# A change to a kernel

A Trainium2 kernel in raw Bass. Each change is traced through the code before it is run; then its result is given, and at the end why.

## The inputs

From the reference program:

~~~python
kernel_name = 'mk_flamingo_gated_d2_seqx_r4_0a4cf0'
~~~

The reference program's inputs, by name, type and shape:

~~~text
x: float32 [2, 1024, 256]
ctx_1024: float32 [2, 77, 256]
mask_BxS2_bf0: bool [2, 77]
g_xattn: float32 [2]
g_ffn: float32 [2]
L0_xattn_Wq: float32 [256, 256]
L0_xattn_bq: float32 [256]
L0_xattn_Wk: float32 [256, 256]
L0_xattn_bk: float32 [256]
L0_xattn_Wv: float32 [256, 256]
L0_xattn_bv: float32 [256]
L0_ffn_w_gate: float32 [768, 256]
L0_ffn_w_up: float32 [768, 256]
L0_ffn_w_down: float32 [256, 768]
L1_xattn_Wq: float32 [256, 256]
L1_xattn_bq: float32 [256]
L1_xattn_Wk: float32 [256, 256]
L1_xattn_bk: float32 [256]
L1_xattn_Wv: float32 [256, 256]
L1_xattn_bv: float32 [256]
L1_xattn_Wo: float32 [256, 256]
L1_xattn_bo: float32 [256]
L1_xattn_logit_scale: float32 [16]
L1_xattn_bias_table: float32 [257, 16]
L1_ffn_w_red: float32 [256, 16]
L1_ffn_wg: float32 [8, 16]
L1_ffn_W1: float32 [8, 256, 512]
L1_ffn_b1: float32 [8, 512]
L1_ffn_W2: float32 [8, 512, 256]
L1_ffn_b2: float32 [8, 256]
~~~

## The kernel

This version passes the check below. Parts that the changes do not touch are left out, as marked.

~~~python
import numpy as np
import concourse.bass as bass
from concourse import mybir
from contextlib import ExitStack
F32 = mybir.dt.float32
BF16 = mybir.dt.bfloat16
I16 = mybir.dt.int16
I32 = mybir.dt.int32
U8 = mybir.dt.uint8
ALU = mybir.AluOpType
ACT = mybir.ActivationFunctionType
AX = mybir.AxisListType
ds = bass.ds
P = 128
NB, S, D = 2, 1024, 256
NT = NB * S // P
TB = S // P
KEYS = 77
CH = D // P
# ... lines 20 to 22 left out
HQK = HQ * KEYS
# ... lines 24 to 36 left out
NEAR = 2
EXT = NEAR * P + KEYS - 1
ROW = D + 2
NMR, RSTD = D, D + 1
KINDS = 5
WHERE = 2
EPS = 1e-5
MAGIC = 1.5 * 2.0 ** 23
U16 = 2.0 ** 16
QMAX = 32767.0
TINY = 1e-12
NEG = -(2.0 ** 126)
NOWHERE = 1 << 20
GATHERS = (1, 1, 2, 4, 4, 4, 4, 3)
AHEAD = 12
MX, MG, MZ, MU, MP = 1, 2, 3, 4, 5
CSC, K1, V1S, WRT_, WGT_, GMS = 1, 2, 3, 4, 5, 6
class Signals:
    def __init__(self, sem):
# ... lines 56 to 63 stand in the diff
        self.ld_ext = sem("ld_ext")
        self.ld_near = sem("ld_near")
        self.keepv_sb = sem("keepv_sb")
        self.ld_w = sem("ld_w")
        self.ld_b = sem("ld_b")
        self.ext_stored = sem("ext_stored")
        self.consts = sem("consts")
        self.pool_consts = sem("pool_consts")
        self.ctxT_ps = sem("ctxT_ps")
        self.ctxT_sb = sem("ctxT_sb")
        self.wq0T_ps = sem("wq0T_ps")
        self.wq0T_sb = sem("wq0T_sb")
        self.k0_ps = sem("k0_ps")
        self.k0_sb = sem("k0_sb")
        self.a0_ps = sem("a0_ps")
        self.a0_sb = sem("a0_sb")
        self.v0_ps = sem("v0_ps")
        self.v0_sb = sem("v0_sb")
        self.els_sb = sem("els_sb")
# ... lines 83 to 94 left out
        self.tg_sb = sem("tg_sb")
# ... lines 96 to 111 left out
        self.xT_ps = sem("xT_ps")
        self.xT_sb = sem("xT_sb")
# ... lines 114 to 197 left out
        self.dve_step = sem("dve_step")
# ... lines 199 to 202 left out
class Chain:
    def __init__(self, eng, sem):
        self.eng, self.sem, self.base, self.n = eng, sem, 0, 0
# ... lines 206 to 211 left out
    def enter(self, i, per):
        self.done, self.per = self.base + self.n, per
        self.base, self.n = self.done + i * per, 0
    def leave(self, times):
        assert self.n == self.per, (self.n, self.per)
        self.base, self.n = self.done + times * self.per, 0
def flamingo_kernel(nc, a, out):
    ctx = ExitStack()
    with ctx:
        def sb(name, shape, dt=F32):
            return ctx.enter_context(nc.sbuf_tensor(name, shape, dt))
        def sem(name):
            return ctx.enter_context(nc.semaphore(name))
        bank = [ctx.enter_context(nc.psum_tensor(f"bank{i}", [P, 512], F32)) for i in range(8)]
        pb = [b[:, :] for b in bank]
        rows_d = nc.dram_tensor("token_rows", [NT * P, ROW], F32).ap()
        ext_d = nc.dram_tensor("bias_by_distance", [H, EXT], F32).ap()
        X = sb("x_rows", [P, NT, ROW])
        YT = sb("yT", [P, CH, NB * S])
        BIGG = sb("big_g", [P, FJ * NB * S])
        BIGU = sb("big_u", [P, FJ * NB * S])
# ... lines 233 to 247 left out
        ident = sb("ident", [P, P])
        flipb = sb("flipb", [P, P], BF16)
        ones = sb("ones", [P, P])
        onesb = sb("onesb", [P, P], BF16)
        before = sb("before", [P, P], BF16)
# ... lines 253 to 256 left out
        warm = sb("warm", [1, 1])
# ... lines 258 to 263 left out
        earlier = sb("earlier", [P, E, E])
# ... lines 265 to 269 left out
        gates = sb("gates", [P, 4])
        tg = sb("tg", [P, 4])
# ... lines 272 to 274 left out
        WV0 = part(BIGU, 1024, [P, CH, D])
        bq0 = sb("bq0", [P, CH])
        bk0 = sb("bk0", [P, CH])
        bv0 = part(BIGU, 8704, [1, D])
        CTXT = part(BIGU, 8960, [P, CH, NB * KEYS])
        WQ0T = part(BIGU, 1536, [P, CH, D])
        K0T = part(BIGU, 2048, [P, CH, NB * KEYS])
        A0 = sb("a0", [P, CH, NB * KEYS])
        V0 = sb("v0", [KEYS, NB, D])
        s0 = part(BIGU, 3072, [P, 4, KEYS])
        R0 = part(BIGU, 3392, [P, NB * KEYS])
# ... lines 286 to 407 left out
        hT = part(YW, 2048, [P, 2, HID])
        res = part(YW, 3072, [P, 2, D])
        ob = part(YW, 3584, [P, 2, D])
        NPB = TB // 2
        FAR = NPB - NEAR // 2
        def position(t):
            return t // TB * TB + (t - NEAR) % TB
        def tile_at(p):
            return p // TB * TB + (p + NEAR) % TB
        s = Signals(sem)
        block = ctx.enter_context(nc.Block())
        @block.sync
        def _(sp):
            def chunks(w):
                return w.rearrange("(c p) n -> p c n", p=P)
            def column(v):
                return v.rearrange("(c p) -> p c", p=P)
            def row(v):
                return v.rearrange("(a n) -> a n", a=1)
# ... lines 427 to 443 stand in the diff
            sp.dma_start(WN[:, 96:144, :].rearrange("p (j q) k -> p j (q k)", j=CH),
                         a["L0_ffn_w_down"].rearrange("(j p) c -> p j c", p=P)).then_inc(s.ld_ffn, 16)
            sp.dma_start(WQ1[:, :, :], chunks(a["L1_xattn_Wq"])).then_inc(s.ld_l1, 16)
            sp.dma_start(WO1[:, :, :], chunks(a["L1_xattn_Wo"])).then_inc(s.ld_l1, 16)
            sp.dma_start(bq1[:, :], column(a["L1_xattn_bq"]), allow_slow_non_contiguous=True).then_inc(s.ld_l1, 16)
            sp.dma_start(bk1[:, :], column(a["L1_xattn_bk"]), allow_slow_non_contiguous=True).then_inc(s.ld_l1, 16)
            sp.dma_start(bo1[:, :], row(a["L1_xattn_bo"]).to_broadcast([P, D])).then_inc(s.ld_l1, 16)
            sp.dma_start(ls[:, :], a["L1_xattn_logit_scale"].rearrange("(h a) -> h a", a=1)).then_inc(s.ld_l1, 16)
            mask = a["mask_BxS2_bf0"].rearrange("b k -> (b k)").rearrange("(a n) -> a n", a=1)
            sp.dma_start(keep8[:, :], mask.to_broadcast([P, NB * KEYS])).then_inc(s.ld_l1, 16)
            sp.dma_start(wg[:, :], a["L1_ffn_wg"]).then_inc(s.ld_l1, 16)
            sp.dma_start(keepc8[:, :], a["mask_BxS2_bf0"].rearrange("b k -> k b"),
                         allow_slow_non_contiguous=True).then_inc(s.ld_l1, 16)
            sp.dma_start(tabT, a["L1_xattn_bias_table"].rearrange("r h -> h r"), allow_slow_non_contiguous=True).then_inc(s.ld_ext, 16)
            sp.wait_ge(s.ext_sb, 1)
            sp.dma_start(ext_d, ext).then_inc(s.ext_stored, 16)
            sp.wait_ge(s.gu_ps, 2 * FJ * NQB)
            sp.dma_start(CTXL, a["ctx_1024"].rearrange("b k d -> k b d")).then_inc(s.ld_late, 16)
            sp.dma_start(WK1, chunks(a["L1_xattn_Wk"])).then_inc(s.ld_late, 16)
# ... lines 463 to 481 left out
            sp.dma_start(rows_t[:, 0:TB, :], X[:, 0:TB, :]).then_inc(s.row_stored, 16)
            sp.dma_start(rows_t[:, TB + NEAR:NT, :], X[:, TB + NEAR:NT, :]).then_inc(s.row_stored, 16)
            sp.wait_ge(s.ln_row, 2)
            sp.dma_start(rows_t[:, TB:TB + NEAR, :], X[:, TB:TB + NEAR, :]).then_inc(s.row_stored, 16)
        @block.gpsimd
        def _(pool):
            c = Chain(pool, s.pool_step)
            c.link(pool.memset(ident[:, :], 0.0))
            c.link(pool.memset(ones[:, :], 1.0))
            c.link(pool.affine_select(out=ident[:, :], in_=ident[:, :], compare_op=ALU.not_equal, fill=1.0,
                                      base=0, pattern=[[-1, P]], channel_multiplier=1))
            pool.tensor_copy(onesb[:, :], ones[:, :])
# ... lines 494 to 497 left out
            pool.memset(warm[:, :], 0.0)
            pool.memset(GM[:, :, :], 0.0)
            pool.memset(mhalf[:, :], -0.5).then_inc(s.consts, 1)
            c.link(pool.affine_select(out=headof[:, :], in_=ones[:, 0:8], compare_op=ALU.is_ge, fill=0.0,
# ... lines 502 to 511 left out
            c.link(pool.affine_select(out=earlier[:, :, :], in_=ones[:, 0:E * E].rearrange("p (a b) -> p a b", a=E),
# ... lines 513 to 524 left out
            pool.tensor_copy(tile_no[:, :, 0:TB - NEAR], turn_b[:, :, NEAR:TB])
            pool.tensor_copy(tile_no[:, :, TB - NEAR:TB], turn_b[:, :, 0:NEAR])
            pool.tensor_copy(vals[:, :, 1], self_i)
            pool.tensor_copy(rank[:, :], rank_i).then_inc(s.pool_consts, 1)
            def rstds(t, mv_ready, done, per):
                pool.wait_ge(mv_ready, t + 4)
                pool.sem_inc(s.pool_past, 1)
                c.link(pool.tensor_scalar(ve[:, :], mv[:, :, 1], EPS, None, ALU.add))
                pool.tensor_tensor(rstd[:, :], ve[:, :], mhalf[:, 0:4], ALU.pow).then_inc(done, 1)
            def rstds_of(a, b, ready, done, n):
                pool.wait_ge(ready, n)
                c.link(pool.tensor_scalar(ve4[:, a:b], mv4[:, a:b, 1], EPS, None, ALU.add))
                pool.tensor_tensor(rstd4[:, a:b], ve4[:, a:b], mhalf[:, a:b], ALU.pow).then_inc(done, 1)
            def quantised(n, part_):
                b = slice(48 * n, 48 * (n + 1))
                if part_ == 0:
                    pool.wait_ge(s.wstep_sb, n + 1)
                    if n:
                        pool.wait_ge(s.wq_sb, n)
                    pool.tensor_tensor(WNI, WN[:, b, :], wrec[:, b].unsqueeze(2).to_broadcast([P, 48, BLK]),
                                       ALU.mult).then_inc(s.wsteps_sb, 1)
                else:
                    pool.wait_ge(s.wround_sb, n + 1)
                    (pool.tensor_tensor(WN[:, b, :], WNI, wscale[:, b].unsqueeze(2).to_broadcast([P, 48, BLK]),
                                              ALU.mult)).then_inc(s.wq_sb, 1)
            def rstds_a(g):
# ... lines 551 to 557 stand in the diff
                if g == 0:
                    pool.wait_ge(s.y_b, 4)
                    quantised(0, 1)
            pool.wait_ge(s.ld_l1, 16 * 9)
            def all_max(n):
                pool.wait_ge(s.am_sb, n)
                k = 2 * (n - 1)
                pool.partition_all_reduce(sc[:, k + 1:k + 2], sc[:, k:k + 1], P,
                                          bass.bass_isa.ReduceOp.max).then_inc(s.ar_sb, 1)
            quantised(1, 0)
            pool.tensor_scalar(mneg[:, :].rearrange("p (b k) -> p b k", b=NB),
                               keep8[:, :].rearrange("p (b k) -> p b k", b=NB)[:, :, ::-1], NEG, None,
                               ALU.mult).then_inc(s.const_sb, 1)
            pool.wait_ge(s.ld_ext, 16)
            c.link(pool.tensor_copy(ext[:, EXT - MAXD + 1:EXT], tabT[:, 0:1].to_broadcast([H, MAXD - 1])))
            pool.tensor_copy(ext[:, 0:EXT - MAXD + 1], tabT[:, 0:EXT - MAXD + 1][:, ::-1]).then_inc(s.ext_sb, 1)
            pool.wait_ge(s.wss_sb, 1)
            pool.tensor_tensor(wss[:, 1:2], wss[:, 0:1], half[:, :], ALU.pow).then_inc(s.wnorm_sb, 1)
            quantised(1, 1)
# ... lines 577 to 584 left out
            for b in range(NB):
                for ci in range(CH):
                    n = (b * CH + ci) * 8
                    last = pool.tensor_tensor(KBD[:, n:n + 8, :],
# ... lines 589 to 597 left out
            pool.tensor_tensor(X[:, :, 0:D], X[:, :, 0:D], bo1[:, :].unsqueeze(1).to_broadcast([P, NT, D]),
# ... lines 599 to 607 left out
            rstds_of(0, TB, s.mv_d, s.rstd_d, TB)
            rstds_of(TB + NEAR, NT, s.mv_d, s.rstd_d, NT - NEAR)
            rstds_of(TB, TB + NEAR, s.mv_d, s.rstd_d, NT)
# ... lines 611 to 623 left out
                pool.wait_ge(s.res_sb, 2 + t + 1)
                pool.indirect_dma_start(out.rearrange("b s d -> (b s) d"),
                                        bass.IndirectOffsetOnAxis(sid[:, t:t + 1], 0),
                                        res[:, t % 2, :], None, bounds_check=NB * S - 1,
                                        oob_is_err=False).then_inc(s.rows_out0 if t % 2 == 0 else s.rows_out1, 16)
            pool.wait_ge(s.row_stored, 16 * 3)
            pool.wait_ge(s.owner_sb, 1)
            for t in range(AHEAD):
                gather(t)
            for t in range(NS):
                rows_out(t)
                if t + AHEAD < NS:
                    gather(t + AHEAD)
            pool.wait_ge(s.rows_out0, 16 * (NS // 2 + 1))
            pool.wait_ge(s.rows_out1, 16 * (NS // 2))
        @block.scalar
        def _(act):
            c = Chain(act, s.act_step)
            def copy(out_, in_, ready, n, done, **k):
# ... lines 643 to 660 stand in the diff
                    act.activation(pa[:, u, :], s0[:, u, :], ACT.Exp, bias=nmax[:, u:u + 1],
                                   accum_out=den[:, g % 2, u:u + 1]).then_inc(s.p0, 1)
            def weights0T(g):
                copy(pTa.rearrange("k u p -> k (u p)"), pb[3][0:KEYS, :], s.pT0_ps, g + 1, s.pT0_sb)
            def y2T_out(g):
                for ci in range(CH):
                    copy(YT[:, ci, g * QB:(g + 1) * QB], pb[6 + ci], s.y2T_ps, CH * g + ci + 1, s.y2T_sb)
            def rounded(n):
# ... lines 669 to 680 stand in the diff
                    rounded(0)
                if g < NT // 4 - 1:
# ... lines 683 to 688 stand in the diff
            y2T_out(2)
            act.wait_ge(s.ld_l1, 16 * 9)
            act.activation(els[:, :], ls[:, :], ACT.Exp).then_inc(s.els_sb, 1)
            for g in range(3):
                copy(FW[:, (3 + g) * 512:(4 + g) * 512], pb[g], s.wT_ps, g + 1, s.wT_sb)
            y2T_out(NT // 4 - 1)
            act.sem_inc(s.gu_sb, FJ)
            for q in range(NQB):
                copy(YT[:, :, q * QB:(q + 1) * QB], YT[:, :, q * QB:(q + 1) * QB], s.tq_y, q + 1, s.nq, bias=-MAGIC)
            act.wait_ge(s.pool_consts, 1)
            def gate_out(q, j):
                copy(GT[:, j, q * QB:(q + 1) * QB], pb[j], s.gu_ps, FJ * q + j + 1, s.gu_sb)
            for q in range(NQB):
                if q == 1:
                    rounded(1)
                if q == 2:
                    rounded(2)
                if q == 3:
                    act.activation(warm[:, :], warm[:, :], ACT.Sigmoid)
                for j in range(FJ):
                    gate_out(q, j)
            for g in range(3):
                copy(FW[:, g * 512:(g + 1) * 512], pb[(6, 7, 0)[g]], s.wT_ps, 3 + g + 1, s.wT_sb)
            act.wait_ge(s.ext_stored, 16)
            act.wait_ge(s.scal_g, 1)
            def up_out(q, first=False):
                for h in range(2):
                    act.wait_ge(s.z_done, 2 * q + h + 1)
                    n3 = ng[:, h, :].rearrange("p (j n) -> p j n", j=3)
                    c.link(act.activation(n3, GT[:, 3 * h:3 * h + 3, ds(q * QB, QB)], ACT.Copy,
                                          scale=sc[:, 13:14]))
                    sigmoid = act.activation(sig[:, h, :], ng[:, h, :], ACT.Sigmoid, scale=sc[:, 12:13])
                    if h:
                        c.link(sigmoid)
                        act.activation(sigi, sig[:, 1, :], ACT.Copy, scale=U16).then_inc(s.sig_done, 1)
                    else:
                        sigmoid.then_inc(s.sig_done, 1)
                    for j in range(3 * h, 3 * h + 3):
                        if j < 2 and first:
                            act.wait_ge(s.um_ps, j + 1)
                        copy(UT_[:, j, ds(q * QB, QB)], pb[j], s.gu_ps, FJ * (NQB + q) + j + 1, s.gu_sb)
# ... lines 730 to 736 left out
            for g in range(3):
                copy(FW[:, (6 + g) * 512:(7 + g) * 512], pb[g], s.wT_ps, 6 + g + 1, s.wT_sb)
            copy(CTXLT, pb[3][:, 0:2 * NB * KEYS].rearrange("p (c n) -> p c n", c=CH), s.ctxL_ps, 1, s.ctxL_sb)
            act.wait_ge(s.scal_z, 1)
            with act.Fori(0, NQB) as q:
                for h in range(2):
                    act.wait_ge(s.p_done, 2 * q + h + 1)
                    act.activation(nz[:, h, :].rearrange("p (j n) -> p j n", j=3),
                                   GT[:, 3 * h:3 * h + 3, ds(q * QB, QB)], ACT.Copy,
                                   scale=sc[:, 22:23] if h else sc[:, 15:16])
                    act.wait_ge(s.scal_u, 1)
                    act.activation(nu[:, h, :].rearrange("p (j n) -> p j n", j=3),
                                   UT_[:, 3 * h:3 * h + 3, ds(q * QB, QB)], ACT.Copy,
                                   scale=sc[:, 17:18]).then_inc(s.nzu_done, 1)
            copy(WRT, pb[6][0:G, 0:D], s.l1_ps, WRT_, s.wrT_sb)
            copy(WGNT[:, :], pb[6][0:G, D:D + E], s.l1_ps, WGT_, s.wgT_sb)
            act.wait_ge(s.keepv_sb, 1)
            for b in range(NB):
                copy(V1[:, b * H:(b + 1) * H, 0:HD], pb[5][0:KEYS, b * D:(b + 1) * D].rearrange("p (n d) -> p n d", d=HD),
                     s.l1_ps, V1S, s.v1_sb, scale=keepv[:, b:b + 1])
            def ints(o, n, k):
                copy(UT_[:, :, ds(o, n)], GT[:, :, ds(o, n)], s.tq_p, k, s.no_done, bias=-MAGIC)
# ... lines 759 to 764 left out
            def y3_out(q):
                for u in range(4):
                    o = position(4 * q + u) * P
                    copy(YT[:, :, o:o + P], pb[4 + u][:, 0:D].rearrange("p (c n) -> p c n", c=CH),
                         s.y3T_ps, 4 + 4 * q + u + 1, s.y3T_sb)
            def y3_out_late(q):
                for k in range(2):
                    o = position(4 * q + 2 * k) * P
                    copy(YT[:, :, o:o + 2 * P].rearrange("p c (u n) -> p u c n", u=2),
# ... lines 774 to 779 left out
            copy(GM[:, :, 0:E], pb[7][:, 0:CH * E].rearrange("p (c e) -> p c e", c=CH), s.l1_ps, GMS, s.gm_sb)
# ... lines 781 to 783 left out
            def weightsT(t, hq, u):
                copy(pT[:, hq * HQ:(hq + 1) * HQ, u * P:(u + 1) * P], pb[6 + u][0:KEYS, :].rearrange("k (h p) -> k h p", h=HQ),
                     s.pT_ps, NQ * t + 2 * hq + u + 1, s.pT_sb)
            def heads_out(t, j):
                copy(oT[:, 2 * j:2 * j + 2, :], pb[j].rearrange("p (a n) -> p a n", a=2), s.oT_ps, t + j + 1, s.oT_sb)
# ... lines 789 to 791 left out
            def exponents(t, hq, u):
                e4 = e_[:, u, hq * HQK:(hq + 1) * HQK]
                act.wait_ge(s.e_sub, NQ * t + 2 * hq + u + 1)
                act.activation(e4, e4, ACT.Exp).then_inc(s.e_exp, 1)
# ... lines 796 to 817 left out
            for b in range(NB):
                pair(b * TB, first=b == 0)
                if b == 0:
                    y3_out_late(NQB - 1)
                with act.Fori(1, FAR) as i:
                    pair(b * TB + 2 * i)
                pair(b * TB + 2 * FAR, last=b == NB - 1)
# ... lines 825 to 827 left out
            def y4T_out(k):
                copy(y4T[:, 2 * k:2 * k + 2, :], pb[(2, 3, 6, 7)[k % 4]].rearrange("p (a d) -> p a d", a=2),
                     s.y4T_ps, 2 * k + 2, s.y4T_sb)
            def logits_out(g):
                copy(lT[:, g, :], pb[(0, 4)[g % 2]][:, 0:P], s.lT_ps, g + 1, s.lT_sb)
# ... lines 833 to 846 left out
            act.activation(EX, LX, ACT.Exp).then_inc(s.ex_sb, 1)
            firsts = [sum(GATHERS[:n]) for n in range(len(GATHERS))]
            def normalised(u, i):
# ... lines 850 to 853 left out
                act.activation(ys[:, u, :], row[:, 0:D], ACT.Identity, scale=row[:, RSTD:RSTD + 1],
                               bias=row[:, NMR:NMR + 1]).then_inc(s.ys_sb, 1)
            def transposed(u, i):
                copy(ysT[:, u, :], pb[u][:, 0:D], s.ysT_ps, 2 * i + u + 1, s.ysT_sb)
# ... lines 858 to 860 left out
            act.activation(warm[:, :], warm[:, :], ACT.Gelu)
# ... lines 862 to 875 left out
            for i in range(NP - 2):
                step(i, (0, 1), (0, 1), (0, 1))
            step(NP - 2, (0, 1), (0, 1), (0,))
            step(NP - 1, (0, 1), (0,), ())
            step(NP, (0,), (), ())
        @block.vector
        def _(dve):
            c = Chain(dve, s.dve_step)
            def stats(tiles, ready, after=None):
                if after is not None:
                    dve.wait_ge(*after)
                    dve.sem_inc(s.dve_past, 1)
                marks = [c.mark(dve.bn_stats(stat[:, u, :], x)) for u, x in enumerate(tiles)]
                dve.wait_ge(s.dve_step, marks[3])
                dve.sem_inc(s.dve_past, 1)
                for u in range(4):
                    dve.bn_aggr(mv[:, u, :], stat[:, u, :]).then_inc(ready, 1)
            def normalise(u, y, x):
                return dve.tensor_scalar(y, x, mv[:, u, 0:1], rstd[:, u:u + 1], ALU.subtract, ALU.mult)
# ... lines 895 to 902 stand in the diff
                    c.mark(dve.bn_stats(stat0[:, u, :], X[:, 4 * g + u, 0:D]))
                dve.wait_ge(s.dve_step, c.base + c.n)
                for u in range(4):
                    dve.bn_aggr(mv4[:, 4 * g + u, :], stat0[:, u, :]).then_inc(s.mv_a, 1)
            def scores0(g):
                b = 4 * g // TB
                dve.wait_ge(s.rstd_a, g + 1)
                if g:
                    dve.wait_ge(s.p0, 4 * g)
                dve.wait_ge(s.s0_ps, g + 1)
                for u in range(4):
                    c.mark(dve.scalar_tensor_tensor(s0[:, u, :], pb[2][:, u * KEYS:(u + 1) * KEYS],
                                                    rstd4[:, 4 * g + u:4 * g + u + 1], R0[:, b * KEYS:(b + 1) * KEYS],
                                                    ALU.mult, ALU.add))
                dve.wait_ge(s.dve_step, c.base + c.n)
                dve.tensor_reduce(nmax[:, :], s0, AX.X, ALU.max, negate=True).then_inc(s.nmax_a, 1)
            def weight_steps(n):
                b = slice(48 * n, 48 * (n + 1))
                c.link(dve.tensor_reduce(wamax[:, b], WN[:, b, :], AX.X, ALU.max, apply_absolute_value=True))
                c.link(dve.tensor_scalar(wscale[:, b], wamax[:, b], 1.0 / 7.0, TINY, ALU.mult, ALU.max))
                dve.reciprocal(wrec[:, b], wscale[:, b]).then_inc(s.wstep_sb, 1)
            def y2_made(g):
                dve.wait_ge(s.rstd_b, g + 1)
                if g:
                    dve.wait_ge(s.y2T_ps, CH * g)
                for u in range(4):
                    normalise(u, y2a[:, u, :], X[:, 4 * g + u, 0:D]).then_inc(s.y_b, 1)
            def y2_largest(g):
                dve.wait_ge(s.y_b, 4 * g + 4)
                c.mark(dve.tensor_reduce(amY[:, g:g + 1], y2a, AX.XY, ALU.max, apply_absolute_value=True))
            dve.wait_ge(s.wq0T_ps, 1)
            c.link(dve.tensor_reduce(wqm, pb[1].rearrange("p (c n) -> p c n", c=CH), AX.X, ALU.add))
            dve.tensor_scalar(wqm, wqm, -1.0 / D, None, ALU.mult).then_inc(s.wqm_sb, 1)
            dve.wait_ge(s.ld_k0, 16 * 3)
            dve.wait_ge(s.k0_ps, 1)
            for ci in range(CH):
# ... lines 939 to 949 stand in the diff
            def attended(g):
                dve.wait_ge(s.p0, 4 * g + 4)
                c.link(dve.reciprocal(rden[:, :], den[:, g % 2, :]))
                for u in range(4):
                    x = X[:, 4 * g + u, 0:D]
                    dve.wait_ge(s.o0_ps, 4 * g + (2 if u < 2 else 4))
                    dve.scalar_tensor_tensor(x, pb[(0 if g == 3 else 4) + u // 2][:, u % 2 * D:(u % 2 + 1) * D], rden[:, u:u + 1], x,
                                             ALU.mult, ALU.add).then_inc(s.x1_done, 1)
            def stats_b(g):
                stats([X[:, 4 * g + u, 0:D] for u in range(4)], s.mv_b, (s.x1_done, 4 * g + 4))
            for g in range(2):
                attended(g)
                stats_b(g)
                scores0(g + 2)
                y2_made(g)
                y2_largest(g)
            attended(2)
            stats_b(2)
            attended(3)
# ... lines 969 to 986 left out
            c.link(dve.tensor_reduce(sc[:, 0:1], amY[:, :], AX.X, ALU.max))
            dve.tensor_scalar(diag[:, :], ident[:, :], sc[:, 0:1], None, ALU.mult).then_inc(s.am_sb, 1)
            dve.wait_ge(s.ar_sb, MX)
            c.link(dve.tensor_reduce(sc[:, 1:2], pb[3][:, 0:P], AX.X, ALU.max))
# ... lines 991 to 1001 left out
            dve.tensor_reduce(wss[:, 0:1], wg2[:, :], AX.X, ALU.add).then_inc(s.wss_sb, 1)
            dve.memset(V1[:, :, HD + 1:VE], 0.0)
            c.link(dve.tensor_scalar(WO1[:, :, :], WO1[:, :, :], tg[:, 1:2], None, ALU.mult))
            dve.tensor_scalar(bo1[:, :], bo1[:, :], tg[:, 1:2], None, ALU.mult).then_inc(s.wo_sb, 1)
# ... lines 1006 to 1011 left out
            c.link(dve.tensor_reduce(nkeep[:, :], kept.rearrange("p (b k) -> p b k", b=NB), AX.X, ALU.add))
# ... lines 1013 to 1018 left out
            with dve.Fori(0, NQB) as q:
                c.enter(q, FJ)
                for j in range(FJ):
                    dve.wait_ge(s.gu_sb, FJ + FJ * q + j + 1)
                    c.mark(dve.tensor_reduce(amG[:, ds(FJ * q + j, 1)], GT[:, j, ds(q * QB, QB)], AX.X, ALU.max,
# ... lines 1024 to 1026 left out
            dve.tensor_reduce(sc[:, 2:3], amG[:, :], AX.X, ALU.max).then_inc(s.am_sb, 1)
# ... lines 1028 to 1051 left out
            def largest_up(q, h, done=0):
                for j in range(3 * h + done, 3 * h + 3):
                    dve.wait_ge(s.gu_sb, FJ + FJ * (NQB + q) + j + 1)
                    c.mark(dve.tensor_reduce(amU[:, ds(FJ * q + j, 1)], UT_[:, j, ds(q * QB, QB)], AX.X, ALU.max,
                                             apply_absolute_value=True))
            def gate_quarter(q, first=False):
                if first:
                    for j in range(2):
                        dve.wait_ge(s.gu_ps, FJ * NQB + j + 1)
                        dve.tensor_reduce(amU[:, j:j + 1], pb[j], AX.X, ALU.max,
# ... lines 1062 to 1080 left out
            dve.tensor_reduce(sc[:, 4:5], amZ[:, :], AX.X, ALU.max).then_inc(s.am_sb, 1)
            dve.tensor_reduce(sc[:, 6:7], amU[:, :], AX.X, ALU.max).then_inc(s.am_sb, 1)
# ... lines 1083 to 1103 left out
            dve.tensor_reduce(sc[:, 8:9], amP[:, :], AX.X, ALU.max).then_inc(s.am_sb, 1)
# ... lines 1105 to 1122 left out
            c.link(dve.tensor_reduce(kmean[:, :, :], K1T[:, :, :].rearrange("p c (b k) -> p c b k", b=NB), AX.X, ALU.add))
# ... lines 1124 to 1130 left out
            scalar(21, sc[:, 19:20], ALU.mult, tg[:, 2:3])
            def x2(t, ps):
                dve.wait_ge(s.dn_ps, t + 1)
                dve.scalar_tensor_tensor(rows(t), ps[:, 0:D], sc[:, 21:22], rows(t),
# ... lines 1135 to 1168 left out
            def quarter(t, k, near=None):
# ... lines 1170 to 1179 left out
                c.link(dve.tensor_reduce(m4, s4, AX.X, ALU.max))
# ... lines 1181 to 1210 left out
            for b in range(NB):
                if b:
                    pair(b * TB, (b - 1) * TB)
                else:
                    first_pair()
                with dve.Fori(1, FAR) as i:
                    c.enter(i - 1, per)
                    pair(b * TB + 2 * i, b * TB + NEAR + 2 * i - 2)
                c.leave(FAR - 1)
                dve.wait_ge(s.near_sb, 1)
                pair(b * TB + 2 * FAR, b * TB + TB - 2, b)
            def router_in(a, b):
                for p in range(a, b):
                    t = tile_at(p)
                    dve.wait_ge(s.rstd_d, 1 if p < TB else 2 if p < NT - NEAR else 3)
                    dve.tensor_scalar(y4[:, p, :], X[:, t, 0:D], mv4[:, t, 0:1], rstd4[:, t:t + 1],
                                      ALU.subtract, ALU.mult).then_inc(s.y_d, 1)
            def ln_rows(a, b):
                dve.tensor_copy(X[:, a:b, RSTD], rstd4[:, a:b])
                return dve.scalar_tensor_tensor(X[:, a:b, NMR], mv4[:, a:b, 0], -1.0, rstd4[:, a:b],
                                                ALU.mult, ALU.mult)
            router_in(0, TB)
            router_in(TB, TB + 2)
            head_out(NT - 2, 0)
            head_out(NT - 2, 1)
            router_in(TB + 2, NT - NEAR)
            residual(NT - 2, (NB - 1) * TB, 0)
            residual(NT - 2, (NB - 1) * TB, 1)
            moments(NT - 2, (NB - 1) * TB)
            ln_rows(0, TB)
            ln_rows(TB + NEAR, NT).then_inc(s.ln_row, 1)
            router_in(NT - NEAR, NT)
            ln_rows(TB, TB + NEAR).then_inc(s.ln_row, 1)
            dve.wait_ge(s.lg_ps, NT // 4)
            lg = pb[1].rearrange("p (t e) -> p t e", e=32)[:, :, 0:E]
            c.link(dve.tensor_reduce(LM[:, :], lg, AX.X, ALU.max))
# ... lines 1247 to 1251 left out
            c.link(dve.tensor_reduce(LM[:, :], OH, AX.X, ALU.max))
            dve.tensor_tensor(OHB[:, :, :], OH, LMB, ALU.is_equal).then_inc(s.oh_sb, 1)
            dve.wait_ge(s.ex_sb, 1)
            c.link(dve.tensor_reduce(coef[:, :], EX, AX.X, ALU.add))
            c.link(dve.reciprocal(coef[:, :], coef[:, :]))
            dve.tensor_scalar(coef[:, :], coef[:, :], tg[:, 3:4], None, ALU.mult).then_inc(s.coef_sb, 1)
            dve.wait_ge(s.cnt_ps, 1)
            c.link(dve.tensor_reduce(tot[:, :], pb[1][:, 0:NT * E].rearrange("p (t e) -> p e t", e=E), AX.X, ALU.add))
# ... lines 1260 to 1263 left out
            c.link(dve.tensor_reduce(start_e[:, :], earlier[:, :, :], AX.X, ALU.add))
# ... lines 1265 to 1267 left out
            c.link(dve.tensor_reduce(LM[:, :], CUM, AX.X, ALU.add))
# ... lines 1269 to 1289 left out
            c.link(dve.tensor_reduce(eslot[:, :], slot[:, :, :], AX.X, ALU.add))
# ... lines 1291 to 1339 left out
        def _(pe):
            def mm(out_, lhsT, rhs, first, last):
                return pe.matmul(out_, lhsT=lhsT, rhs=rhs, start=first, stop=last)
            pe.wait_ge(s.consts, 1)
            pe.wait_ge(s.ld_l0, 16 * 2)
            for ci in range(CH):
                for b in range(NB):
                    o = (ci * NB + b) * KEYS
                    ins = pe.transpose(pb[0][:, o:o + KEYS], CTX[:, b, ci * P:(ci + 1) * P], ident[0:KEYS, 0:KEYS])
            ins.then_inc(s.ctxT_ps, 1)
            for dj in range(CH):
                for ci in range(CH):
                    ins = pe.transpose(pb[1][:, dj * D + ci * P:dj * D + (ci + 1) * P],
                                       WQ0[:, ci, dj * P:(dj + 1) * P], ident[:, :])
            ins.then_inc(s.wq0T_ps, 1)
            def keysT(ps, w, ctx, done):
                for dj in range(CH):
                    for ci in range(CH):
                        ins = mm(ps[:, dj * NB * KEYS:(dj + 1) * NB * KEYS], w[:, ci, dj * P:(dj + 1) * P],
                                 ctx[:, ci, :], ci == 0, ci == CH - 1)
                ins.then_inc(done, 1)
            def values(ps, w, bias, ctx, done):
                for b in range(NB):
                    for ci in range(CH):
                        mm(ps[0:KEYS, b * D:(b + 1) * D], ctx[:, ci, b * KEYS:(b + 1) * KEYS], w[:, ci, :], ci == 0, False)
                    ins = mm(ps[0:KEYS, b * D:(b + 1) * D], ones[0:1, 0:KEYS], bias, False, True)
                ins.then_inc(done, 1)
# ... lines 1367 to 1372 stand in the diff
                for dj in range(CH):
                    mm(pb[3][:, ci * NB * KEYS:(ci + 1) * NB * KEYS], WQ0T[:, dj, ci * P:(ci + 1) * P], K0T[:, dj, :],
                       dj == 0, dj == CH - 1)
            for dj in range(CH):
# ... lines 1377 to 1395 stand in the diff
                if g:
                    pe.wait_ge(s.nmax_a, g)
                for u in range(4):
                    for ci in range(CH):
                        ins = mm(pb[2][:, u * KEYS:(u + 1) * KEYS], xTa[:, ci, u * P:(u + 1) * P], A0[:, ci, sl],
                                 ci == 0, ci == CH - 1)
                ins.then_inc(s.s0_ps, 1)
            def weights0T(g):
                for u in range(4):
                    pe.wait_ge(s.p0, 4 * g + u + 1)
                    ins = pe.transpose(pb[3][0:KEYS, u * P:(u + 1) * P], pa[:, u, :], ident[:, :])
                ins.then_inc(s.pT0_ps, 1)
            def attended0(g):
                pe.wait_ge(s.pT0_sb, g + 1)
                if g in (1, 2):
                    pe.wait_ge(s.x1_done, 4 * g)
                if g == 3:
                    pe.wait_ge(s.xT_sb, CH * NT // 4)
                for u in range(4):
                    mm(pb[(0 if g == 3 else 4) + u // 2][:, u % 2 * D:(u % 2 + 1) * D], pTa[:, u, :], V0[:, 4 * g // TB, :],
                       True, True).then_inc(s.o0_ps, 1)
            def y2_in(g):
                pe.wait_ge(s.y_b, 4 * g + 4)
                if g:
                    pe.wait_ge(s.y2T_sb, CH * g)
                for ci in range(CH):
# ... lines 1422 to 1441 stand in the diff
            y2_in(1)
            attended0(3)
            y2_in(2)
            WF = TMP[:, 0:4608]
            src = [1536 + j * D + ci * P for ci in range(CH) for j in range(FJ)]
            src += [j * D + ci * P for ci in range(CH) for j in range(FJ)]
            src += [3072 + o * F + j * P for j in range(FJ) for o in range(CH)]
            def weightsT(w, ps):
                for k in range(4):
                    ins = pe.transpose(ps[:, k * P:(k + 1) * P], WF[:, src[4 * w + k]:src[4 * w + k] + P], ident[:, :])
                ins.then_inc(s.wT_ps, 1)
            pe.wait_ge(s.wq_sb, 1)
            pe.wait_ge(s.x1_done, NT)
            for g in range(3):
                weightsT(3 + g, pb[g])
            y2_in(NT // 4 - 1)
            pe.wait_ge(s.am_sb, MX)
            mm(pb[3][:, 0:P], ones[:, :], diag[:, :], True, True).then_inc(s.ar_sb, 1)
            pe.wait_ge(s.wT_sb, 3)
            pe.wait_ge(s.y2T_sb, CH * NQB)
            for n, w in enumerate((WGT, WUT)):
# ... lines 1463 to 1468 left out
                with pe.Fori(0, NQB) as q:
                    if n == 0:
                        pe.wait_ge(s.nq, q + 1)
                    for j in range(FJ):
                        pe.wait_ge(s.gu_sb, FJ * (n * NQB + q) + j + 1)
                        for ci in range(CH):
                            ins = mm(pb[j], w[:, ci, j * P:(j + 1) * P], YT[:, ci, ds(q * QB, QB)], ci == 0, ci == CH - 1)
                        ins.then_inc(s.gu_ps, 1)
            def layer1_operands():
# ... lines 1478 to 1481 left out
                for ci in range(CH):
                    for b in range(NB):
                        o = (ci * NB + b) * KEYS
                        ins = pe.transpose(pb[3][:, o:o + KEYS], CTXL[:, b, ci * P:(ci + 1) * P], ident[0:KEYS, 0:KEYS])
# ... lines 1486 to 1488 left out
                for ci in range(CH):
                    ins = mm(pb[4][:, ci:ci + 1], expand[:, ci * P:(ci + 1) * P], hscale[:, :], True, True)
# ... lines 1491 to 1493 left out
                values(pb[5], WV1, bv1, CTXLT, s.l1_ps)
                for ci in range(CH):
                    ins = pe.transpose(pb[6][0:G, ci * P:(ci + 1) * P], WR[:, ci, :], ident[:, :])
# ... lines 1497 to 1499 left out
                pe.transpose(pb[6][0:G, D:D + E], wgn[:, :], ident[0:E, 0:E]).then_inc(s.l1_ps, 1)
                pe.wait_ge(s.wgT_sb, 1)
                for ci in range(CH):
                    ins = mm(pb[7][:, ci * E:(ci + 1) * E], WRT[:, ci * P:(ci + 1) * P], WGNT[:, :], True, True)
# ... lines 1504 to 1506 left out
            def down_tile(t, ps):
                pe.wait_ge(s.no_done, t + 1 if t < 2 else t // 2 + 2)
                for j in range(FJ):
                    ins = mm(ps[:, 0:D], UT_[:, j, t * P:(t + 1) * P], WDT[:, j, :], j == 0, j == FJ - 1)
# ... lines 1511 to 1516 left out
            def queries(t):
                for dj in range(CH):
                    for ci in range(CH):
                        ins = mm(pb[4][:, dj * 2 * P:(dj + 1) * 2 * P], WQ1[:, ci, dj * P:(dj + 1) * P],
# ... lines 1521 to 1545 left out
            def scores(b, t, hq, near, first):
                cols = slice(hq * HQK, (hq + 1) * HQK)
                ci, n = hq // 2, (b * CH + hq // 2) * 8 + (hq % 2) * HQ
                for u in range(2):
                    ps = pb[2 + u][:, 0:HQK]
                    if hq or not first:
                        pe.wait_ge(s.e_sub, NQ * t + 2 * hq + u - 1)
                    ins = mm(ps, qT[:, ci, u * P:(u + 1) * P], KBD[:, n:n + HQ, :].rearrange("p h k -> p (h k)"), True, True)
                    ins.then_inc(s.s_ps, 1)
            def weightsT(t, hq):
                for u in range(2):
                    pe.wait_ge(s.e_exp, NQ * t + 2 * hq + u + 1)
                    for h in range(HQ):
                        ins = pe.transpose(pb[6 + u][0:KEYS, h * P:(h + 1) * P],
                                           e_[:, u, hq * HQK + h * KEYS:hq * HQK + (h + 1) * KEYS], ident[:, :])
                    ins.then_inc(s.pT_ps, 1)
            def heads(b, t, hq):
                pe.wait_ge(s.pT_sb, NQ * t + 2 * hq + 2)
                for g in range(HQ):
                    h = hq * HQ + g
                    ins = mm(pb[hq // 2][g * VE:(g + 1) * VE, hq % 2 * 2 * P:(hq % 2 + 1) * 2 * P], V1[:, b * H + h, :],
# ... lines 1567 to 1569 left out
            def tokens_back(t):
                pe.wait_ge(s.oT_sb, t + 2)
                for u in range(2):
                    for hq in range(NQ):
                        ins = pe.transpose(pb[(4, 1)[u]][:, hq * P:(hq + 1) * P], oT[:, hq, u * P:(u + 1) * P], ident[:, :])
                    ins.then_inc(s.o_ps, 1)
            def project_in(t):
                for u in range(2):
                    pe.wait_ge(s.att_sb, t + u + 1)
                    for ci in range(CH):
                        ins = pe.transpose(pb[5][:, (CH * u + ci) * P:(CH * u + ci + 1) * P],
                                           att[:, u, ci * P:(ci + 1) * P], ident[:, :])
                ins.then_inc(s.attT_ps, 2)
            def project(t):
                pe.wait_ge(s.attT_sb, t + 2)
                for u in range(2):
                    for ci in range(CH):
                        ins = mm(pb[5][:, u * D:(u + 1) * D], attT[:, u, ci * P:(ci + 1) * P], WO1[:, ci, :],
# ... lines 1588 to 1644 left out
            for b in range(NB):
                if b:
                    pair(b, b * TB, False, b - 1)
                with pe.Fori(1, FAR) as i:
                    pair(b, b * TB + 2 * i, False, b)
                if b == 0:
                    pe.wait_ge(s.y3T_sb, 12)
                pair(b, b * TB + 2 * FAR, True, b, b == NB - 1)
            def y4_in(k):
# ... lines 1654 to 1657 left out
                ps = pb[(2, 3, 6, 7)[k % 4]]
                for u in range(2):
                    pe.wait_ge(s.y_d, 2 * k + u + 1)
                    transposed(ps[:, u * D:(u + 1) * D], y4[:, 2 * k + u, :], s.y4T_ps)
            def logits(g):
# ... lines 1663 to 1665 left out
                for ci in range(CH):
                    for u in range(4):
                        ins = mm(pb[(0, 4)[g % 2]][32 * u:32 * (u + 1), 0:P], GM[:, ci, :],
                                 y4T[:, 4 * g + u, ci * P:(ci + 1) * P], ci == 0, ci == CH - 1)
                ins.then_inc(s.lT_ps, 1)
            def logits_back(g):
                pe.wait_ge(s.lT_sb, g + 1)
                pe.transpose(pb[1][:, g * P:(g + 1) * P], lT[:, g, :], ident[:, :]).then_inc(s.lg_ps, 1)
# ... lines 1674 to 1697 left out
            mm(pb[1][:, 0:NT * E], onesb[:, :], oh, True, True)
            mm(pb[0][:, 0:NT * E], before[:, :], oh, True, False)
            for t in range(NT - 1):
                n = NT - 1 - t
                ins = mm(pb[0][:, (t + 1) * E:NT * E].rearrange("p (t e) -> p t e", e=E), onesb[:, :],
# ... lines 1703 to 1705 left out
            for t in range(NT):
                pe.wait_ge(s.at_row_sb, t // 4 + 1)
                ins = mm(pb[7][:, 0:WHERE * NS], AT_ROW[:, t, :], PLACE[:, t, :], t == 0, t == NT - 1)
            ins.then_inc(s.owner_ps, 1)
            pe.wait_ge(s.place_sb, 2)
            for t in range(NT):
                ins = mm(pb[6][:, 0:(KINDS - WHERE) * NS], AT_ROW[:, t, :], SHARE[:, t, :], t == 0, t == NT - 1)
# ... lines 1713 to 1720 left out
            def layer1(u, i):
                e = pe.value_load(EXPS[0:1, ds(2 * i + u, 1)], min_val=0, max_val=E - 1)
                pe.wait_ge(s.ysT_sb, 2 * i + u + 1)
                for ci in range(CH):
                    ins = mm(pb[2 + u], ysT[:, u, ci * P:(ci + 1) * P], W1f[:, ds(e * (CH * HID) + ci * HID, HID)],
                             ci == 0, ci == CH - 1)
                ins.then_inc(s.h_ps, 1)
            def hiddenT(u, i):
                pe.wait_ge(s.gelu_sb, 2 * i + u + 1)
                for j in range(HJ):
                    ins = pe.transpose(pb[4 + u][:, j * P:(j + 1) * P], hb[:, u, j * P:(j + 1) * P], ident[:, :])
                ins.then_inc(s.hT_ps, 1)
            def layer2(u, i):
# ... lines 1734 to 1736 left out
                for j in range(HJ):
                    ins = mm(pb[6 + u][:, 0:D], hT[:, u, j * P:(j + 1) * P], W2f[:, ds(e * (HJ * D) + j * D, D)],
# ... lines 1739 to 1776 left out
~~~

## The check

Each version is built for the chip and then run in the instruction-level simulator with its race detector on. The run must end, and the outputs must be finite and agree with the reference within bounds. A version can fail by a data race, a semaphore race, a deadlock, NaN or inf, wrong values, a read of memory that it has not written, or a refusal by the build. The simulator fills memory that was never written with NaN and refuses most reads of bytes that still belong to an earlier tile. The race detector takes semaphore waits and drains, with what follows from them, as order. Queue order serves between TensorE's matmuls and transposes, except in the row-tile case below; on another engine it does not order a compute instruction's write after an earlier compute instruction's read, whatever the distance. It also counts as data races, when nothing orders them, two engines on one PSUM bank and 32-partition quadrant, reads included; two matmuls from different row tiles of one tiling mode into one bank and quadrant; and two Pool instructions in which different Q7 cores both read or both write the same 16 partitions, the cores being counted from each operand's start partition. A wait on an engine's compute instruction covers its earlier compute instructions. Most reads of SBUF or PSUM bytes last written under another tensor's name are refused, padding included.

## Change 1, to the kernel above

~~~diff
--- before.py
+++ after.py
@@ -56,8 +56,7 @@
         self.ld_l0 = sem("ld_l0")
         self.ld_k0 = sem("ld_k0")
         self.ld_v0 = sem("ld_v0")
-        self.ld_x = sem("ld_x")
-        self.ld_x1 = sem("ld_x1")
+        self.ld_x = [sem(f"ld_x{g}") for g in range(NT // 4)]
         self.ld_gate = sem("ld_gate")
         self.ld_ffn = sem("ld_ffn")
         self.ld_l1 = sem("ld_l1")
@@ -427,17 +426,20 @@
             sp.dma_start(CTX, a["ctx_1024"].rearrange("b k d -> k b d")).then_inc(s.ld_l0, 16)
             sp.dma_start(WQ0, chunks(a["L0_xattn_Wq"])).then_inc(s.ld_l0, 16)
             sp.dma_start(WK0, chunks(a["L0_xattn_Wk"])).then_inc(s.ld_k0, 16)
+            def tokens(g):
+                b, t = 4 * g // TB, 4 * g % TB
+                sp.dma_start(X[:, 4 * g:4 * g + 4, 0:D],
+                             a["x"][b].rearrange("(t p) d -> p t d", p=P)[:, t:t + 4, :]).then_inc(s.ld_x[g], 16)
+            tokens(0)
             sp.dma_start(bk0[:, :], column(a["L0_xattn_bk"]), allow_slow_non_contiguous=True).then_inc(s.ld_k0, 16)
             sp.dma_start(bq0[:, :], column(a["L0_xattn_bq"]), allow_slow_non_contiguous=True).then_inc(s.ld_k0, 16)
-            def tokens(b):
-                sp.dma_start(X[:, b * TB:(b + 1) * TB, 0:D],
-                             a["x"][b].rearrange("(t p) d -> p t d", p=P)).then_inc((s.ld_x, s.ld_x1)[b], 16)
-            tokens(0)
+            tokens(1)
+            tokens(2)
             sp.dma_start(WV0, chunks(a["L0_xattn_Wv"])).then_inc(s.ld_v0, 16)
+            tokens(3)
             sp.dma_start(bv0, row(a["L0_xattn_bv"])).then_inc(s.ld_v0, 16)
             for n, g in enumerate(("g_xattn", "g_ffn")):
                 sp.dma_start(gates[:, 2 * n:2 * n + 2], row(a[g]).to_broadcast([P, 2])).then_inc(s.ld_v0, 16)
-            tokens(1)
             for n, w in enumerate(("L0_ffn_w_gate", "L0_ffn_w_up")):
                 sp.dma_start(WN[:, n * 48:(n + 1) * 48, :].rearrange("p (j q) k -> p j (q k)", j=FJ),
                              a[w].rearrange("(j p) c -> p j c", p=P)).then_inc((s.ld_gate, s.ld_ffn)[n], 16)
@@ -551,7 +553,7 @@
                 rstds_of(4 * g, 4 * g + 4, s.mv_a, s.rstd_a, 4 * g + 4)
             for g in range(NT // 4):
                 rstds_a(g)
-            pool.wait_ge(s.v0_ps, 1)
+            pool.wait_ge(s.v0_ps, NB)
             quantised(0, 0)
             for g in range(NT // 4):
                 rstds(4 * g, s.mv_b, s.rstd_b, 2)
@@ -643,18 +645,18 @@
                 act.wait_ge(ready, n)
                 act.activation(out_, in_, ACT.Copy, **k).then_inc(done, 1)
             act.wait_ge(s.consts, 1)
+            act.activation(warm[:, :], warm[:, :], ACT.Exp)
             copy(CTXT, pb[0][:, 0:2 * NB * KEYS].rearrange("p (c n) -> p c n", c=CH), s.ctxT_ps, 1, s.ctxT_sb)
             act.wait_ge(s.wqm_sb, 1)
             for dj in range(CH):
                 act.activation(WQ0T[:, dj, :], pb[1][:, dj * D:(dj + 1) * D], ACT.Identity,
                                bias=wqm[:, dj:dj + 1]).then_inc(s.wq0T_sb, 1)
-            act.wait_ge(s.ld_v0, 16 * 4)
-            act.activation(tg[:, :], gates[:, :], ACT.Tanh).then_inc(s.tg_sb, 1)
-            copy(A0[:, :, :], pb[3][:, 0:2 * NB * KEYS].rearrange("p (c n) -> p c n", c=CH), s.a0_ps, 1, s.a0_sb)
-            copy(R0, pb[3][:, 320:320 + NB * KEYS], s.a0_ps, 1, s.a0_sb)
             def xT_out(g):
                 for ci in range(CH):
                     copy(xTa[:, ci, :], pb[ci], s.xT_ps, CH * g + ci + 1, s.xT_sb)
+            xT_out(0)
+            copy(A0[:, :, :], pb[3][:, 0:2 * NB * KEYS].rearrange("p (c n) -> p c n", c=CH), s.a0_ps, 1, s.a0_sb)
+            copy(R0, pb[3][:, 320:320 + NB * KEYS], s.a0_ps, 1, s.a0_sb)
             def weights0(g):
                 act.wait_ge(s.nmax_a, g + 1)
                 for u in range(4):
@@ -669,12 +671,14 @@
                 act.wait_ge(s.wsteps_sb, n + 1)
                 c.link(act.activation(WNI, WNI, ACT.Copy, bias=MAGIC))
                 act.activation(WNI, WNI, ACT.Copy, bias=-MAGIC).then_inc(s.wround_sb, 1)
-            xT_out(0)
+            def values0(b):
+                copy(V0[:, b, :], pb[(4, 6)[b]][0:KEYS, 0:D], s.v0_ps, b + 1, s.v0_sb, scale=tg[0:KEYS, 0:1])
+            xT_out(1)
+            act.wait_ge(s.ld_v0, 16 * 4)
+            act.activation(tg[:, :], gates[:, :], ACT.Tanh).then_inc(s.tg_sb, 1)
             weights0(0)
             act.wait_ge(s.tg_sb, 1)
-            copy(V0[:, :, :], pb[4][0:KEYS, :].rearrange("p (b n) -> p b n", b=NB), s.v0_ps, 1, s.v0_sb,
-                 scale=tg[0:KEYS, 0:1])
-            xT_out(1)
+            values0(0)
             for g in range(NT // 4):
                 weights0T(g)
                 if g == 1:
@@ -683,6 +687,8 @@
                     weights0(g + 1)
                 if g < NT // 4 - 2:
                     xT_out(g + 2)
+                if g == 0:
+                    values0(1)
                 if g == 1:
                     y2T_out(0)
             y2T_out(1)
@@ -895,8 +901,7 @@
             def rows(t):
                 return X[:, ds(t, 1), 0:D].rearrange("p a d -> p (a d)")
             def moments0(g):
-                if g % 2 == 0:
-                    dve.wait_ge((s.ld_x, s.ld_x1)[g // 2], 16)
+                dve.wait_ge(s.ld_x[g], 16)
                 if g:
                     dve.wait_ge(s.mv_a, 4 * g)
                 for u in range(4):
@@ -939,11 +944,10 @@
                 ins = dve.tensor_scalar(K0T[:, ci, :], pb[2][:, ci * NB * KEYS:(ci + 1) * NB * KEYS],
                                         bk0[:, ci:ci + 1], D ** -0.5, ALU.add, ALU.mult)
             ins.then_inc(s.k0_sb, 1)
-            for g in range(3):
+            for g in range(NT // 4):
                 moments0(g)
             dve.wait_ge(s.a0_sb, 2)
             scores0(0)
-            moments0(3)
             dve.wait_ge(s.ld_gate, 16)
             weight_steps(0)
             scores0(1)
@@ -1367,6 +1371,19 @@
             pe.wait_ge(s.ctxT_sb, 1)
             pe.wait_ge(s.ld_k0, 16 * 3)
             keysT(pb[2], WK0, CTXT, s.k0_ps)
+            def transposed(ps, y, done):
+                for ci in range(CH):
+                    ins = pe.transpose(ps[:, ci * P:(ci + 1) * P], y[:, ci * P:(ci + 1) * P], ident[:, :])
+                ins.then_inc(done, 1)
+            def x_in(g):
+                pe.wait_ge(s.ld_x[g], 16)
+                if g:
+                    pe.wait_ge(s.xT_sb, CH * g)
+                for ci in range(CH):
+                    for u in range(4):
+                        ins = pe.transpose(pb[ci][:, u * P:(u + 1) * P], X[:, 4 * g + u, ci * P:(ci + 1) * P], ident[:, :])
+                    ins.then_inc(s.xT_ps, 1)
+            x_in(0)
             pe.wait_ge(s.wq0T_sb, CH)
             pe.wait_ge(s.k0_sb, 1)
             for ci in range(CH):
@@ -1377,19 +1394,10 @@
                 ins = mm(pb[3][:, 320:320 + NB * KEYS], bq0[:, dj:dj + 1].to_broadcast([P, P]), K0T[:, dj, :],
                          dj == 0, dj == CH - 1)
             ins.then_inc(s.a0_ps, 1)
-            def transposed(ps, y, done):
+            def values0(b, ps):
                 for ci in range(CH):
-                    ins = pe.transpose(ps[:, ci * P:(ci + 1) * P], y[:, ci * P:(ci + 1) * P], ident[:, :])
-                ins.then_inc(done, 1)
-            def x_in(g):
-                if g % 2 == 0:
-                    pe.wait_ge((s.ld_x, s.ld_x1)[g // 2], 16)
-                if g:
-                    pe.wait_ge(s.xT_sb, CH * g)
-                for ci in range(CH):
-                    for u in range(4):
-                        ins = pe.transpose(pb[ci][:, u * P:(u + 1) * P], X[:, 4 * g + u, ci * P:(ci + 1) * P], ident[:, :])
-                    ins.then_inc(s.xT_ps, 1)
+                    mm(ps[0:KEYS, 0:D], CTXT[:, ci, b * KEYS:(b + 1) * KEYS], WV0[:, ci, :], ci == 0, False)
+                mm(ps[0:KEYS, 0:D], ones[0:1, 0:KEYS], bv0, False, True).then_inc(s.v0_ps, 1)
             def scores0(g):
                 sl = slice(4 * g // TB * KEYS, (4 * g // TB + 1) * KEYS)
                 pe.wait_ge(s.xT_sb, CH * (g + 1))
@@ -1422,20 +1430,24 @@
                     for u in range(4):
                         ins = pe.transpose(pb[6 + ci][:, u * P:(u + 1) * P], y2a[:, u, ci * P:(ci + 1) * P], ident[:, :])
                     ins.then_inc(s.y2T_ps, 1)
-            x_in(0)
             pe.wait_ge(s.a0_sb, 2)
             scores0(0)
+            x_in(1)
             pe.wait_ge(s.ld_v0, 16 * 4)
-            values(pb[4], WV0, bv0, CTXT, s.v0_ps)
-            x_in(1)
+            values0(0, pb[4])
             for g in range(3):
-                weights0T(g)
+                if g:
+                    weights0T(g)
                 scores0(g + 1)
                 if g == 0:
-                    pe.wait_ge(s.v0_sb, 1)
+                    weights0T(0)
+                if g in (0, 2):
+                    pe.wait_ge(s.v0_sb, g // 2 + 1)
                 attended0(g)
                 if g < 2:
                     x_in(g + 2)
+                if g == 0:
+                    values0(1, pb[6])
                 if g == 1:
                     y2_in(0)
             weights0T(3)
~~~

### Trace

1. The diff, hunk by hunk.
- Signals: `ld_x` and `ld_x1` become four semaphores `ld_x[g]`, NT // 4 = 4.
- SP: tokens are loaded as four DMAs of four tiles each into `X[:, 4g:4g+4, 0:D]`, with `tokens(0)` ahead of bk0 and bq0.
- Pool: the wait before `quantised(0, 0)` rises from `v0_ps` 1 to NB = 2.
- ACT, start: a warm Exp is added. `xT_out(0)` moves ahead of the A0 and R0 copies, and the Tanh moves later.
- ACT, V0: the copy splits into `values0(0)` from pb[4] and `values0(1)` from pb[6]. `xT_out(1)` comes before `weights0(0)`.
- DVE: `moments0(g)` waits on `ld_x[g]` for every g, and all four run before `scores0(0)`.
- PE, start: `x_in(0)` (pb[0], pb[1], `xT_ps`) moves between `keysT(pb[2], ...)` and `pe.wait_ge(s.wq0T_sb, CH)`.
- PE, loop: V0 is made in two halves, `x_in(1)` precedes the first half, and `scores0(1)` precedes `weights0T(0)`.

2. Token DMAs. For g = 0, 1, 2, 3, b = 0, 0, 1, 1 and t = 0, 4, 0, 4. Destination tiles are 0..3, 4..7, 8..11, 12..15, and sources match. Each semaphore has one DMA of 16, so `wait_ge(s.ld_x[g], 16)` means the whole transfer landed. The Trainium skill warns about two DMAs sharing a semaphore with an intermediate wait; one semaphore per chunk avoids this. The printed lines hold no remaining use of `s.ld_x1`. Closed.

3. Warm Exp. `pool.memset(warm[:, :], 0.0)` precedes `mhalf ... .then_inc(s.consts, 1)` on Pool, and ACT waits for consts 1. A wait on an engine's compute instruction covers earlier compute instructions of that engine, so warm is written before the read. Closed.

4. PE start. The order is now:
- transposes of CTX into pb[0], `ctxT_ps` 1;
- transposes of WQ0 into pb[1], `wq0T_ps` 1;
- `pe.wait_ge(s.ctxT_sb, 1)`, `pe.wait_ge(s.ld_k0, 16 * 3)`, keysT into pb[2];
- `x_in(0)`: `pe.wait_ge(s.ld_x[0], 16)`; g = 0, so no `xT_sb` wait; four transposes into pb[0], `xT_ps` 1, four into pb[1], `xT_ps` 2;
- only then `pe.wait_ge(s.wq0T_sb, CH)` and `k0_sb`.

Are the old contents of both banks already read out? For pb[0] the reader is the CTXT copy, which increments `ctxT_sb`. PE has waited for 1. Bank 0 closes.

5. Bank 1 has two readers of the WQ0 transposes. DVE: `dve.wait_ge(s.wq0T_ps, 1)` then `dve.tensor_reduce(wqm, pb[1]...)`, whose result leads to `wqm_sb`. ACT: `act.wait_ge(s.wqm_sb, 1)` then, for dj = 0 and 1, `act.activation(WQ0T[:, dj, :], pb[1][:, dj * D:(dj + 1) * D], ...)`, incrementing `wq0T_sb` to 2.

Does any wait passed by PE before `x_in(0)` imply these? `ctxT_sb` 1 comes from the ACT copy before both WQ0T activations, so it covers neither. It implies nothing about DVE's reduce. `ld_k0` 48 comes from three SP DMAs, and `ld_x[0]` 16 from another; in the printed SP lines these loads wait for neither ACT nor DVE. The CTXT copy also waits on `ctxT_ps`, not `wqm_sb`. PE's own queue orders its writes, not other engines' reads.

So the eight `x_in(0)` transposes include four writes of pb[1][:, 0:512], all partitions, unordered with DVE's read of the same bytes and with both ACT reads. The `wq0T_sb` wait that would follow from those reads stands after the writes. In the original order `x_in(0)` came after that wait, so the move lost it.

6. Could the gap be hidden by left-out lines? Lines 1367 to 1372 stand in the diff entirely: the waits on `ctxT_sb` and `ld_k0`, keysT, the two waits and the `for ci`. The `keysT` body is printed and has no wait. Nothing is hidden between the WQ0 transposes and `x_in(0)`. A late arrival of x would not order the accesses either. The finding stands.

7. Deadlock first? ACT copies CTXT, waits for `wqm_sb` (DVE, from `wq0T_ps` 1), makes WQ0T, then `xT_out(0)` waits for `xT_ps` 1 and 2. PE reaches `x_in(0)` without needing ACT beyond `ctxT_sb`. PE then waits for `wq0T_sb` 2 and `k0_sb` 1, both obtainable. ACT takes `a0_ps`, giving `a0_sb` 2. `scores0(0)` needs `xT_sb` 2; `x_in(1)` needs 2. `xT_out(1)` gets `xT_ps` 3 and 4, then Tanh, then `weights0(0)` needs `nmax_a` 1 from DVE after `a0_sb` 2, `rstd_a` 1 and `s0_ps` 1. No cycle.

8. xTa reuse: `xT_out(1)` overwrites xTa after `xT_ps` 3, whose transpose follows PE's `scores0(0)` matmuls; the wait covers them. Closed.

9. Loop, g = 0: `scores0(1)` waits for `nmax_a` 1, so pb[2] and R0's first use are past. `weights0T(0)` writes pb[3] after `a0_sb` 2. `attended0(0)` needs `v0_sb` 1 from `values0(0)`, so pb[4] is evacuated. `x_in(2)` needs `xT_sb` 4. `values0(1, pb[6])` raises `v0_ps` to 2. ACT copies it after `xT_out(2)`. g = 1: `attended0(1)` reads V0[:, 0] and waits for `pT0_sb` 2, an ACT increment after `values0(1)`, so `y2_in(0)` may write pb[6]. g = 2: waits `v0_sb` 2 and reads V0[:, 1]. Closed.

10. Pool: `quantised(0, 0)` writes WNI after `v0_ps` 2, hence after both halves read WV0 and CTXT. Where xTa and WNI lie is left out, so whether `xT_out(0)` could overlay WQ0T cannot be tested.

11. Weighing. The pb[1] conflict exists on every run, since no chain orders it; it is between TensorE writes and VectorE and ScalarE reads of one bank in all quadrants. Wrong WQ0T values would be a consequence only if x arrives early. No deadlock precedes it and all operands have legal forms. The forecast is a data race on PSUM bank 1.

Verdict before the run: it fails with a data race (chance of passing: 4 in 100).

### Result

The version failed with a data race.

~~~text
PsumBankConflict: PSUM bank conflict (core 0): PE WRITE(bank1) and the earlier DVE READ(bank1) both use PSUM bank 1, partitions 0-31, and nothing orders them: the earlier instruction is DVE instruction #1 and engine PE is only synchronized with DVE instructions through #0.
Prior Instruction I-1318 : DVE TensorReduce wait:S[wq0T_ps]>=1 out=[dt.float32@big_u_set+3552:[[12288, 128], [1, 2]]] in=[dt.float32@bank1_set:[[512, 128], [256, 2], [1, 256]]] op=AluOpType.add axis=AxisListType.X  update:S[dve_step]++1
Current Instruction I-3094 :  PE Matmult out=[dt.float32@bank1_set:[[512, 128], [1, 128]]] in=[dt.float32@ident_set:[[128, 128], [1, 128]], dt.float32@x_rows_set+128:[[4128, 128], [1, 128]]] start_tensor_calc=True stop_tensor_calc=True is_transpose=True tile_size=(128, 128) tile_position=(0, 0) 
~~~

## Trying a fix

Step 5 found this fault: instruction I-3094 is an `x_in(0)` transpose into bank1, and I-1318 is DVE's `wqm` reduction after `wq0T_ps`. The repair needs `wq0T_sb` 2 before `x_in(0)`, which also covers both ACT reads.

~~~diff
--- before.py
+++ after.py
@@ -1384,6 +1384,6 @@
                         ins = pe.transpose(pb[ci][:, u * P:(u + 1) * P], X[:, 4 * g + u, ci * P:(ci + 1) * P], ident[:, :])
                     ins.then_inc(s.xT_ps, 1)
+            pe.wait_ge(s.wq0T_sb, CH)
             x_in(0)
-            pe.wait_ge(s.wq0T_sb, CH)
             pe.wait_ge(s.k0_sb, 1)
             for ci in range(CH):
~~~

ACT raises `wq0T_sb` to 2 only after `wqm_sb`, so the wait orders DVE's reduction and both ACT reads before the transposes. Neither engine needs `x_in(0)` for that, so no cycle arises, and no count changes. `x_in(0)` still precedes the A0 matmuls. The remaining risk is an overlay in left-out lines, such as `xTa`, `pTa` or `WNI` over operands now read later; the printed bank chains hold. Chance of passing: 88 in 100.

The patched version passed the check.

The pass confirms that the `wq0T_sb` wait orders `x_in(0)` after the bank 1 reads, and that no second fault was hidden. It does not show how often a chip would meet the overlap; the patched version was not run on a chip. The patch cures the fault. It gives up only the overlap of `x_in(0)` with DVE's `wqm` work and the WQ0T copies, and for bank 1 that overlap was the fault; the transposes still precede the A0 matmuls. No other printed place needs mending.

## Why change 1 failed

The deciding rule comes from the stated check: a TensorE write must be ordered after another engine's earlier read of the same PSUM bank and quadrant, and PE's queue orders only PE's own instructions. Before the change `x_in(0)` stood behind the `wq0T_sb` wait, which protected bank 1.

The fault is real on a chip: the Trainium skill's PSUM page says a TensorE write overlapping a VectorE read in one bank and quadrant raises `PSUM_COLLISION` and gives wrong data. An early write would also replace WQ0 values before they are read.

The trace in hindsight. Step 5 decided it, and step 6 confirmed that no left-out line intervenes. The message names the DVE read; the ACT reads are shown only by the code. Step 10 rested on left-out layout, the place of `xTa` and `WNI`, and stayed open. The patched version leaves `xT_out(0)` where the change put it, so its pass settles that overlay for the simulator only. It also supports the closings of steps 7 to 9: no deadlock, and no conflict over xTa, V0 or `pb[6]`.

To carry over. When a PE block that writes PSUM is moved earlier past a semaphore wait, list every other engine that may still read or write a bank and 32-partition quadrant that it writes, and check that the waits left in front imply that each of those accesses is complete.
